# Scan and back stages: semaphore start biases and wait thresholds in the scan, and an extra peeled trip of the back stage's quad loop

A Trainium2 kernel in raw Bass, reviewed for correctness before it was run.

## The reference

~~~python
import numpy as np
import jax
import jax.numpy as jnp
def _softmax(x, axis=-1):
    return jax.nn.softmax(x, axis=axis)
def _gelu(x):
    return jax.nn.gelu(x, approximate=True)
def _silu(x):
    return jax.nn.silu(x)
def _sigmoid(x):
    return jax.nn.sigmoid(x)
def _layernorm(x, axis=-1, eps=1e-05):
    m = jnp.mean(x, axis=axis, keepdims=True)
    v = jnp.var(x, axis=axis, keepdims=True)
    return (x - m) / jnp.sqrt(v + eps)
def _scatter_add(tgt, idx, src, axis=0):
    return tgt.at[idx].add(src)
def _segment_sum(src, seg, n):
    return jax.ops.segment_sum(src, seg, n)
kernel_name = 'mk_cond_resid_d2_seqx_r2_4241dc'
def setup_inputs(seed: int=0):
    np.random.seed(seed)
    _w = jnp.asarray
    def _rec_inputs():
        import jax
        import jax.numpy as jnp
        _rk = jax.random.key(seed)
        x = -0.0003929 + 0.9999 * jax.random.normal(jax.random.fold_in(_rk, 1), (64, 128, 512), jnp.float32)
        _lenS = 128 - jax.random.randint(jax.random.fold_in(_rk, 7), (64,), 0, max(1, 128 // 4) + 1, jnp.int32)
        _lenS2 = 128 - jax.random.randint(jax.random.fold_in(_rk, 8), (64,), 0, max(1, 128 // 4) + 1, jnp.int32)
        cond_2048 = 0.00782532 + 1.00527 * jax.random.normal(jax.random.fold_in(_rk, 11), (64, 1024), jnp.float32)
        return (x, cond_2048)
    x, cond_2048 = _rec_inputs()
    def _L0_cond_setup():
        import jax, jax.numpy as jnp
        import numpy as np
        B, S, D_MODEL, D_INNER, D_STATE = (4, 2048, 512, 1024, 16)
        key = jax.random.key(seed)
        ks = jax.random.split(key, 12)
        inp = {'x': jax.random.normal(ks[0], (B, S, D_MODEL), jnp.float32), 't_emb': jax.random.normal(ks[1], (B, D_INNER), jnp.float32), 'W_in': jax.random.normal(ks[2], (2 * D_INNER, D_MODEL), jnp.float32) * 0.02, 'W_conv': jax.random.normal(ks[3], (D_INNER, 1, 4), jnp.float32) * 0.1, 'b_conv': jnp.zeros((D_INNER,), jnp.float32), 'ln_g': jnp.ones((D_INNER,), jnp.float32), 'ln_b': jnp.zeros((D_INNER,), jnp.float32), 'W_xproj': jax.random.normal(ks[4], (3 * D_STATE, D_INNER), jnp.float32) * 0.02, 'W_dt': jax.random.normal(ks[5], (D_STATE, D_STATE), jnp.float32) * 0.01, 'b_dt': jax.random.uniform(ks[6], (D_STATE,), jnp.float32) * 0.1, 'A_log': jax.random.normal(ks[7], (D_STATE,), jnp.float32) * 0.1, 'D': jnp.ones((D_INNER,), jnp.float32) * 0.1, 'W_out': jax.random.normal(ks[8], (D_MODEL, D_INNER), jnp.float32) * 0.02}
        return inp
    _L0_cond_all = _L0_cond_setup()
    _L0_cond_in = {k: v for k, v in _L0_cond_all.items() if k in ('W_in', 'W_conv', 'b_conv', 'ln_g', 'ln_b', 'W_xproj', 'W_dt', 'b_dt', 'A_log', 'D', 'W_out')}
    del _L0_cond_all
    def _L1_cond_setup():
        import jax, jax.numpy as jnp
        import numpy as np
        EPS_IN = 1e-05
        EPS_DM = 1e-08
        def _dcoef(weight, style):
            return jax.lax.rsqrt(jnp.einsum('oi,bi->bo', jnp.square(weight), jnp.square(style)) + EPS_DM)
        key = jax.random.key(seed)
        ks = jax.random.split(key, 7)
        B, S, H = (8, 512, 512)
        lim = 1.0 / np.sqrt(H)
        u = lambda k, shp: jax.random.uniform(k, shp, jnp.float32, -lim, lim)
        return {'x': jax.random.normal(ks[0], (B, S, H), jnp.float32), 'q_weight': u(ks[1], (H, H)), 'k_weight': u(ks[2], (H, H)), 'v_weight': u(ks[3], (H, H)), 'w_weight': u(ks[4], (H, H)), 'u_weight': u(ks[5], (H, H)), 'styles': jax.random.normal(ks[6], (B, 2 * H), jnp.float32) * 0.5 + 1.0, 'num_heads': 16}
    _L1_cond_all = _L1_cond_setup()
    _L1_cond_in = {k: v for k, v in _L1_cond_all.items() if k in ('q_weight', 'k_weight', 'v_weight', 'w_weight', 'u_weight')}
    del _L1_cond_all
    return {'x': x, 'cond_2048': cond_2048, 'L0_cond_W_in': _L0_cond_in['W_in'], 'L0_cond_W_conv': _L0_cond_in['W_conv'], 'L0_cond_b_conv': _L0_cond_in['b_conv'], 'L0_cond_ln_g': _L0_cond_in['ln_g'], 'L0_cond_ln_b': _L0_cond_in['ln_b'], 'L0_cond_W_xproj': _L0_cond_in['W_xproj'], 'L0_cond_W_dt': _L0_cond_in['W_dt'], 'L0_cond_b_dt': _L0_cond_in['b_dt'], 'L0_cond_A_log': _L0_cond_in['A_log'], 'L0_cond_D': _L0_cond_in['D'], 'L0_cond_W_out': _L0_cond_in['W_out'], 'L1_cond_q_weight': _L1_cond_in['q_weight'], 'L1_cond_k_weight': _L1_cond_in['k_weight'], 'L1_cond_v_weight': _L1_cond_in['v_weight'], 'L1_cond_w_weight': _L1_cond_in['w_weight'], 'L1_cond_u_weight': _L1_cond_in['u_weight']}
def reference(x, cond_2048, L0_cond_W_in, L0_cond_W_conv, L0_cond_b_conv, L0_cond_ln_g, L0_cond_ln_b, L0_cond_W_xproj, L0_cond_W_dt, L0_cond_b_dt, L0_cond_A_log, L0_cond_D, L0_cond_W_out, L1_cond_q_weight, L1_cond_k_weight, L1_cond_v_weight, L1_cond_w_weight, L1_cond_u_weight):
    import jax
    import jax.numpy as jnp
    def _L0_cond_ref(x, t_emb, W_in, W_conv, b_conv, ln_g, ln_b, W_xproj, W_dt, b_dt, A_log, D, W_out):
        import jax, jax.numpy as jnp
        import numpy as np
        B, S, D_MODEL, D_INNER, D_STATE = (4, 2048, 512, 1024, 16)
        d_inner = W_conv.shape[0]
        d_state = A_log.shape[0]
        xr, gate = jnp.split(x @ W_in.T, 2, axis=-1)
        xr = xr + t_emb[:, None, :]
        xc = jax.lax.conv_general_dilated(xr.transpose(0, 2, 1), W_conv, (1,), [(3, 0)], feature_group_count=d_inner, dimension_numbers=('NCH', 'OIH', 'NCH')) + b_conv[None, :, None]
        xc = jax.nn.silu(xc).transpose(0, 2, 1)
        mu = xc.mean(-1, keepdims=True)
        var = xc.var(-1, keepdims=True)
        xn = (xc - mu) / jnp.sqrt(var + 1e-05) * ln_g + ln_b
        Bm, Cm, dt = jnp.split(xn @ W_xproj.T, 3, axis=-1)
        dt = jnp.tanh(dt @ W_dt.T + b_dt) * 0.01
        A = -jnp.tanh(A_log)
        Ad = 1.0 + dt * A
        Bd = Bm * jnp.minimum(jnp.linalg.norm(xn, axis=-1, keepdims=True), 1.0)
        h0 = jnp.zeros((xn.shape[0], d_state, d_inner), xn.dtype)
        def step(h, inputs):
            ad, bd, xt, ct = inputs
            h = jnp.clip(h * ad[:, :, None] + bd[:, :, None] * xt[:, None, :], -10.0, 10.0)
            yt = jnp.einsum('bd,bdh->bh', ct, h)
            return (h, yt)
        _, ys = jax.lax.scan(step, h0, (Ad.transpose(1, 0, 2), Bd.transpose(1, 0, 2), xn.transpose(1, 0, 2), Cm.transpose(1, 0, 2)))
        y = ys.transpose(1, 0, 2) + D * xn
        return y * jax.nn.silu(gate) @ W_out.T
    def _L1_cond_ref(x, q_weight, k_weight, v_weight, w_weight, u_weight, styles, num_heads):
        import jax, jax.numpy as jnp
        import numpy as np
        EPS_IN = 1e-05
        EPS_DM = 1e-08
        def _dcoef(weight, style):
            return jax.lax.rsqrt(jnp.einsum('oi,bi->bo', jnp.square(weight), jnp.square(style)) + EPS_DM)
        B, S, H = x.shape
        nh = num_heads
        d = H // nh
        scale = jnp.asarray(d, x.dtype) ** (-0.5)
        s1 = styles[:, :H]
        s2 = styles[:, H:]
        x = x * s1[:, None, :]
        mu = jnp.mean(x, axis=-1, keepdims=True)
        var = jnp.mean(jnp.square(x - mu), axis=-1, keepdims=True)
        x = (x - mu) * jax.lax.rsqrt(var + EPS_IN)
        q_dc = _dcoef(q_weight, s1)
        k_dc = _dcoef(k_weight, s1)
        v_dc = _dcoef(v_weight, s1)
        w_dc = _dcoef(w_weight, s2)
        u_dc = _dcoef(u_weight, s2)
        def heads(t):
            return t.reshape(B, S, nh, d).transpose(0, 2, 1, 3)
        q = heads(jnp.einsum('bsh,oh->bso', x, q_weight) * q_dc[:, None, :])
        k = heads(jnp.einsum('bsh,oh->bso', x, k_weight) * k_dc[:, None, :])
        v_flat = jnp.einsum('bsh,oh->bso', x, v_weight) * v_dc[:, None, :] * s2[:, None, :]
        skip = v_flat
        v = heads(v_flat)
        attn = jnp.einsum('bhqd,bhkd->bhqk', q, k) * scale
        attn = jax.nn.softmax(attn, axis=-1)
        out = jnp.einsum('bhqk,bhkd->bhqd', attn, v).transpose(0, 2, 1, 3).reshape(B, S, H)
        out = jnp.einsum('bsh,oh->bso', out, w_weight) * w_dc[:, None, :]
        skip = jnp.einsum('bsh,oh->bso', skip, u_weight) * u_dc[:, None, :]
        return out + skip
    x = x + _L0_cond_ref(x, cond_2048, L0_cond_W_in, L0_cond_W_conv, L0_cond_b_conv, L0_cond_ln_g, L0_cond_ln_b, L0_cond_W_xproj, L0_cond_W_dt, L0_cond_b_dt, L0_cond_A_log, L0_cond_D, L0_cond_W_out)
    x = x + _L1_cond_ref(x, L1_cond_q_weight, L1_cond_k_weight, L1_cond_v_weight, L1_cond_w_weight, L1_cond_u_weight, cond_2048, 16)
    return x
_drawn_inputs = setup_inputs
def setup_inputs(seed=0):
    import zlib
    import numpy as np
    out = dict(_drawn_inputs(seed))
    spreads = {'L0_cond_b_conv': (0.0, 0.1),
     'L0_cond_ln_g': (1.0, 0.2),
     'L0_cond_ln_b': (0.0, 0.1),
     'L0_cond_D': (0.10000000149011612, 0.6)}
    factors = {'L0_cond_W_dt': 34.311, 'L0_cond_b_dt': 27.143, 'L0_cond_A_log': 8.0}
    for name, (base, spread) in spreads.items():
        noise = np.random.default_rng([zlib.crc32(name.encode()), seed]).standard_normal(out[name].shape)
        drawn = base * np.exp(spread * noise) if base else spread * noise
        out[name] = jnp.asarray(drawn.astype(out[name].dtype))
    for name, factor in factors.items():
        out[name] = (out[name] * factor).astype(out[name].dtype)
    return out
~~~

## The kernel before

This version passed the check below.

Parts that the change does not touch are left out, as marked.

~~~python
from contextlib import ExitStack
import concourse.bass as bass
from concourse import mybir
F32 = mybir.dt.float32
BF16 = mybir.dt.bfloat16
ALU = mybir.AluOpType
ACT = mybir.ActivationFunctionType
AX_X = mybir.AxisListType.X
P = 128
NB, S, D, DI, NS = 64, 128, 512, 1024, 16
NP = 3 * NS
NQ = NB // 4
KC, DC = D // P, DI // P
GB = P // NS
NG = NB // GB
HALF = NB // 2
GH = NG // 2
TB = 8
NTB = S // TB
PAIRS = [(0, 0), (0, 1), (0, 2), (1, 0), (1, 1), (2, 0)]
KR = GB * len(PAIRS)
NH, HD = 16, 32
LN_EPS, DC_EPS = 1e-5, 1e-8
CLIP = 10.0
class Memory:
    def __init__(self, nc, ctx, prefix):
        self.nc, self.ctx, self.prefix = nc, ctx, prefix
    def sb(self, name, shape, dtype=F32):
        return self.ctx.enter_context(self.nc.sbuf_tensor(self.prefix + name, shape, dtype))
    def ps(self, name, shape):
        return self.ctx.enter_context(self.nc.psum_tensor(self.prefix + name, shape, F32))
    def sem(self, name):
        return self.ctx.enter_context(self.nc.semaphore(self.prefix + name))
def reached(engine, semaphore, value):
    if not (isinstance(value, int) and value <= 0):
        engine.wait_ge(semaphore, value)
def over(ap, shape):
    return ap.to_broadcast(shape)
def coefficients(nc, d, k):
    with ExitStack() as ctx:
        m = Memory(nc, ctx, "co_")
        weight = m.sb("weight", [P, 2, KC, D])
# ... lines 43 to 117 left out
def front(nc, d, k):
    with ExitStack() as ctx:
        m = Memory(nc, ctx, "fr_")
        win = m.sb("win", [P, KC, DI])
# ... lines 122 to 148 left out
        block = ctx.enter_context(nc.Block())
        def quads(engine, step):
            step(0, 0, True, False, False)
            step(1, 1, True, True, False)
            with engine.Fori(0, NQ // 2 - 2) as j:
                step(2 * j + 2, 0, True, True, True)
                step(2 * j + 3, 1, True, True, True)
            step(NQ - 2, 0, True, True, True)
            step(NQ - 1, 1, True, True, True)
            step(NQ, 0, False, True, True)
        @block.sync
        def _(sp):
# ... lines 161 to 173 left out
            def step(q, par, main, nat, late):
                if main:
                    reached(sp, xr_ready, DC * q)
                    if not (isinstance(q, int) and q == NQ - 1):
                        sp.dma_start(xT[:, 1 - par], d["xT"][bass.ds(q + 1, 1)].rearrange("o p c n -> (o p) c n")).then_inc(x_loaded[1 - par], 16)
                for b in range(4):
# ... lines 180 to 320 left out
            split(NB - 1, 1, 1, 3)
        @block.gpsimd
        def _(pool):
            pool.wait_ge(consts, 64)
            def gains(n, u):
                pool.wait_ge(xhat_ready, n + 1)
                nc.gpsimd.tensor_tensor(xn[:, u], xn[:, u], rows[:, 0], ALU.mult).then_inc(xn_step, 1)
                pool.wait_ge(xn_step, n + 1)
                nc.gpsimd.tensor_tensor(xn[:, u], xn[:, u], rows[:, 1], ALU.add).then_inc(xn_ready, 1)
                pool.wait_ge(xn_ready, n + 1)
                reached(pool, dx_out[u], 8 * n - 8 * u)
                nc.gpsimd.tensor_tensor(dx[:, u], xn[:, u], rows[:, 2], ALU.mult).then_inc(dx_ready, 1)
            def step(q, par, main, nat, late):
                for b in range(4):
                    if nat:
                        n = 4 * q + b - 4
                        pool.wait_ge(mom_ready, n + 1)
                        if b == 0:
                            reached(pool, taken, q - 2)
                        nc.gpsimd.tensor_tensor(stats[:, 1 - par, b, 0:1], var[:, b % 2], k["powers"][:, 0:1], ALU.pow).then_inc(rs_step, 1)
                        pool.wait_ge(rs_step, 2 * n + 1)
                        nc.gpsimd.tensor_tensor(stats[:, 1 - par, b, 1:2], moments[:, b % 2, 0:1], stats[:, 1 - par, b, 0:1], ALU.mult).then_inc(rs_step, 1)
                        pool.wait_ge(rs_step, 2 * n + 2)
                        nc.gpsimd.tensor_tensor(stats[:, 1 - par, b, 1:2], stats[:, 1 - par, b, 1:2], k["powers"][:, 2:3], ALU.mult).then_inc(rs_ready, 1)
                        gains(n, b % 2)
            quads(pool, step)
def projections(nc, d, k):
    with ExitStack() as ctx:
        m = Memory(nc, ctx, "pr_")
        shift = m.sb("shift", [P, NB, NP])
        norm = m.sb("norm", [P, NB])
        half = m.sb("half", [P, NB])
        b_all = m.sb("b_all", [P, NB, NS])
        b_rest = m.sb("b_rest", [P, 2, NB, NS])
        b_parts = m.sb("b_parts", [P, 3, NB * NS], BF16)
        c_all = m.sb("c_all", [P, NB * NS])
        dt_all = m.sb("dt_all", [P, NB * NS])
        dtT = m.sb("dtT", [P, NG * S])
        chunks = m.sb("chunks", [P, 2, NTB, 2, GH, TB])
        minus_a = m.sb("minus_a", [P, 1])
        cT_ps, dtT_ps, dt_ps = m.ps("cT_ps", [P, NG, S]), m.ps("dtT_ps", [P, NG, S]), m.ps("dt_ps", [P, NG * S])
        sem = m.sem
        dve, capped, rooted, tanh_a, b_out, turned_c, turned_dt = (sem("dve"), sem("capped"), sem("rooted"), sem("tanh_a"), sem("b_out"),
                                                                  sem("turned_c"), sem("turned_dt"))
        dtT_ready, dt_ready, tanh_ready, chunks_ready, chunk_out, split, natural = (sem("dtT_ready"), sem("dt_ready"), sem("tanh_ready"),
            sem("chunks_ready"), sem("chunk_out"), sem("split"), sem("natural"))
        block = ctx.enter_context(nc.Block())
        proj, stats, fold = k["proj"], k["stats"], k["fold"]
        @block.vector
        def _(dv):
            done = 0
            def chained(op):
                nonlocal done
                done += 1
                op.then_inc(dve, 1)
                dv.wait_ge(dve, done)
            nc.vector.tensor_scalar(norm[:], stats[:, :, 2], 1.0, None, ALU.min).then_inc(capped, 1)
            chained(nc.vector.tensor_tensor(proj[:], proj[:], over(stats[:, :, 0:1], [P, NB, NP]), ALU.mult))
            chained(nc.vector.tensor_tensor(shift[:], over(stats[:, :, 1:2], [P, NB, NP]),
                                            over(fold[:, 0].unsqueeze(1), [P, NB, NP]), ALU.mult))
            chained(nc.vector.tensor_tensor(proj[:], proj[:], shift[:], ALU.add))
            chained(nc.vector.tensor_tensor(proj[:], proj[:], over(fold[:, 1].unsqueeze(1), [P, NB, NP]), ALU.add))
            nc.vector.tensor_copy(dt_all[:].rearrange("p (b s) -> p b s", s=NS), proj[:, :, 2 * NS:NP]).then_inc(natural, 1)
            nc.vector.tensor_copy(c_all[:].rearrange("p (b s) -> p b s", s=NS), proj[:, :, NS:2 * NS]).then_inc(natural, 1)
            dv.wait_ge(rooted, 1)
            chained(nc.vector.tensor_tensor(b_all[:], proj[:, :, 0:NS], over(half[:].unsqueeze(2), [P, NB, NS]), ALU.mult))
            flat = b_all[:].rearrange("p b s -> p (b s)")
            for i in range(3):
                rest = flat if i == 0 else b_rest[:, i - 1].rearrange("p b s -> p (b s)")
                op = nc.vector.tensor_copy(b_parts[:, i], rest)
                if i == 2:
                    op.then_inc(split, 1)
                else:
                    chained(op)
                    chained(nc.vector.tensor_tensor(b_rest[:, i].rearrange("p b s -> p (b s)"), rest, b_parts[:, i], ALU.subtract))
            dv.wait_ge(turned_dt, 1)
            nc.vector.tensor_copy(dtT[:], dtT_ps[:].rearrange("p g t -> p (g t)")).then_inc(dtT_ready, 1)
            dv.wait_ge(turned_c, 1)
            for g in range(NG):
                nc.vector.tensor_copy(chunks[:, g // GH, :, 1, g % GH], cT_ps[:, g].rearrange("p (n t) -> p n t", t=TB))
            dv.wait_ge(tanh_a, 1)
            chained(nc.vector.tensor_scalar(minus_a[:], k["alog"][:], -0.01, None, ALU.mult))
            dv.wait_ge(tanh_ready, 2)
            for g in range(NG):
                op = nc.vector.tensor_scalar(chunks[:, g // GH, :, 0, g % GH], dtT[:, g * S:(g + 1) * S].rearrange("p (n t) -> p n t", t=TB),
                                             minus_a[:], 1.0, ALU.mult, ALU.add)
            chained(op)
            nc.vector.memset(chunks[:, :, 0, 0, :, 0:1], 0.0).then_inc(chunks_ready, 1)
        @block.gpsimd
        def _(pool):
            pool.wait_ge(capped, 1)
            nc.gpsimd.tensor_tensor(half[:], norm[:], over(k["powers"][:, 1:2], [P, NB]), ALU.pow).then_inc(rooted, 1)
        @block.tensor
        def _(pe):
            for i, (src, ps, turned) in enumerate(((dt_all, dtT_ps, turned_dt), (c_all, cT_ps, turned_c))):
                pe.wait_ge(natural, i + 1)
                for g in range(NG):
                    mm = pe.transpose(ps[:, g], src[:, g * P:(g + 1) * P], k["ident"][:])
                mm.then_inc(turned, 1)
            pe.wait_ge(dtT_ready, 1)
            for i in range(2):
                pe.matmul(dt_ps[:, i * 512:(i + 1) * 512], k["blockdt"][:], dtT[:, i * 512:(i + 1) * 512],
                          start=True, stop=True).then_inc(dt_ready, 1)
        @block.scalar
        def _(act):
            nc.scalar.activation(k["alog"][:], k["alog"][:], ACT.Tanh).then_inc(tanh_a, 1)
            act.wait_ge(dt_ready, 2)
            for i in range(2):
                nc.scalar.activation(dtT[:, i * 512:(i + 1) * 512], dt_ps[:, i * 512:(i + 1) * 512], ACT.Tanh,
                                     bias=k["bdt"][:]).then_inc(tanh_ready, 1)
        @block.sync
        def _(sp):
            sp.wait_ge(split, 1)
            for i in range(3):
                sp.dma_start(d["bparts"][i].rearrange("g t c -> t g c"), b_parts[:, i].rearrange("t (g c) -> t g c", c=P)).then_inc(b_out, 16)
            sp.wait_ge(chunks_ready, 1)
            for h in range(2):
                sp.dma_start(d["chunks"][h].rearrange("n p c -> p n c"), chunks[:, h].rearrange("p n a g t -> p n (a g t)")).then_inc(chunk_out, 16)
            sp.wait_ge(b_out, 48)
            sp.wait_ge(chunk_out, 32)
def scan(nc, d, k):
    with ExitStack() as ctx:
        m = Memory(nc, ctx, "sc_")
        x_rows = m.sb("x_rows", [KR, 2, GH, TB * 512], BF16)
        b_rows = m.sb("b_rows", [KR, 2, GH, TB, P], BF16)
        mask = m.sb("mask", [KR, P], BF16)
        ac = m.sb("ac", [P, 2, 2, GH, TB])
        c_cols = m.sb("c_cols", [P, 2, GH, TB, 32])
        state = m.sb("state", [P, 2, GH, 512])
        raw = m.sb("raw", [P, GH, 512])
        dx = m.sb("dx", [P, 2, 2, 512])
        y = m.sb("y", [P, 2, 512])
        bx_ps = [m.ps(f"bx_ps{g}", [P, 512]) for g in range(GH)]
        y_ps = [m.ps(f"y_ps{i}", [P, 512]) for i in range(2)]
        sem = m.sem
        x_loaded, b_loaded, ac_loaded, dx_loaded = ([sem(f"{n}{i}") for i in range(2)] for n in ("x_loaded", "b_loaded", "ac_loaded", "dx_loaded"))
        b_masked, c_ready, bx_ready, raw_ready, clipped, y_done, y_added = (sem("b_masked"), sem("c_ready"), sem("bx_ready"),
            sem("raw_ready"), sem("clipped"), sem("y_done"), sem("y_added"))
        y_out = [sem("y_out0"), sem("y_out1")]
        mask_ready = sem("mask_ready")
        Y_BIAS, ADD_BIAS = TB, 2
        block = ctx.enter_context(nc.Block())
        def blocks(engine, step):
            for hb in range(2):
                with engine.Fori(0, 2) as dh:
                    with engine.Fori(0, NTB // 2) as j:
                        for par in range(2):
                            step(hb, dh, j, par, hb * 2 * NTB + dh * NTB + 2 * j + par)
        @block.sync
        def _(sp):
            def step(hb, dh, j, par, n):
                sp.wait_ge(y_done, TB * n)
                b0 = hb * HALF
                for i, (px, pb) in enumerate(PAIRS):
                    rows = slice(GB * i, GB * (i + 1))
                    src = d["xparts"][px, bass.ds(dh, 1), b0:b0 + HALF, bass.ds(2 * TB * j + TB * par, TB)]
                    sp.dma_start(x_rows[rows, par], src.rearrange("o (g b) t c -> (o b) g (t c)", b=GB)).then_inc(x_loaded[par], 16)
                    src = d["bparts"][pb:pb + 1, hb * GH:(hb + 1) * GH, bass.ds(2 * TB * j + TB * par, TB)]
                    sp.dma_start(b_rows[rows, par].rearrange("b g t c -> b g (t c)"),
                                 over(src.rearrange("o g t c -> o g (t c)"), [GB, GH, TB * P])).then_inc(b_loaded[par], 16)
                sp.dma_start(ac[:, par].rearrange("p a g t -> p (a g t)"),
                             d["chunks"][hb, bass.ds(2 * j + par, 1)].rearrange("o p c -> (o p) c")).then_inc(ac_loaded[par], 16)
                sp.wait_ge(y_added, 2 * n)
                for u in range(2):
                    src = d["dx"][b0:b0 + HALF, bass.ds(2 * TB * j + TB * par + 4 * u, 4), bass.ds(512 * dh, 512)]
                    sp.dma_start(dx[:, par, u], src).then_inc(dx_loaded[par], 16)
            blocks(sp, step)
        @block.gpsimd
        def _(pool):
            pool.wait_ge(mask_ready, 1)
            def step(hb, dh, j, par, n):
                jj = hb * NTB + dh * (NTB // 2) + j
                pool.wait_ge(b_loaded[par], 96 * jj + 96)
                for g in range(GH):
                    op = nc.gpsimd.tensor_tensor(b_rows[:, par, g], b_rows[:, par, g], over(mask[:].unsqueeze(1), [KR, TB, P]), ALU.mult)
                op.then_inc(b_masked, 1)
                pool.wait_ge(ac_loaded[par], 16 * jj + 16)
                pool.wait_ge(y_done, TB * n)
                for g in range(GH):
                    for u in range(2):
                        op = nc.gpsimd.tensor_tensor(c_cols[:, par, g, 4 * u:4 * u + 4], k["head_mask"][:],
                                                     over(ac[:, par, 1, g, 4 * u:4 * u + 4].unsqueeze(2), [P, 4, 32]), ALU.mult)
                op.then_inc(c_ready, 1)
            blocks(pool, step)
        @block.tensor
        def _(pe):
            def step(hb, dh, j, par, n):
                jj = hb * NTB + dh * (NTB // 2) + j
                pe.wait_ge(x_loaded[par], 96 * jj + 96)
                pe.wait_ge(b_masked, n + 1)
                def drive(t):
                    for g in range(GH):
                        pe.wait_ge(raw_ready, GH * TB * n + GH * t + g + 1)
                        pe.matmul(bx_ps[g][:], b_rows[:, par, g, t], x_rows[:, par, g, t * 512:(t + 1) * 512],
                                  start=True, stop=True).then_inc(bx_ready, 1)
                def read(t):
                    if t % 4 == 0:
                        pe.wait_ge(y_added, 2 * n + t // 4 + 1)
                    pe.wait_ge(clipped, GH * TB * n + GH * (t + 1) + GH)
                    for g in range(GH):
                        mm = pe.matmul(y_ps[t // 4][32 * g:32 * g + 32, :], c_cols[:, par, g, t], state[:, t % 2, g],
                                       start=t % 4 == 0, stop=t % 4 == 3)
                    mm.then_inc(y_done, 1)
                drive(0)
                pe.wait_ge(c_ready, n + 1)
                for t in range(TB):
                    if t < TB - 1:
                        drive(t + 1)
                    read(t)
            blocks(pe, step)
        @block.vector
        def _(dv):
            nc.vector.memset(state[:, 0], 0.0).then_inc(y_done, Y_BIAS)
            nc.vector.memset(y[:], 0.0).then_inc(y_added, ADD_BIAS)
            nc.vector.memset(raw[:], 0.0).then_inc(raw_ready, GH)
            nc.vector.tensor_copy(mask[:], k["pick_mask"][:]).then_inc(mask_ready, 1)
            nc.vector.memset(state[:, 1], 0.0).then_inc(clipped, GH)
            def step(hb, dh, j, par, n):
                jj = hb * NTB + dh * (NTB // 2) + j
                dv.wait_ge(ac_loaded[par], 16 * jj + 16)
                def advance(t, g):
                    at = GH * TB * n + GH * t + g
                    dv.wait_ge(bx_ready, at + 1)
                    dv.wait_ge(clipped, at + 1)
                    nc.vector.scalar_tensor_tensor(out=raw[:, g], in0=state[:, (t + 1) % 2, g], scalar=ac[:, par, 0, g, t:t + 1],
                                                   in1=bx_ps[g][:], op0=ALU.mult, op1=ALU.add).then_inc(raw_ready, 1)
                def clip(t, g):
                    at = GH * TB * n + GH * t + g
                    dv.wait_ge(raw_ready, at + 1 + GH)
                    if g == 0:
                        dv.wait_ge(y_done, TB * n + t + Y_BIAS - 1)
                    nc.vector.tensor_scalar(state[:, t % 2, g], raw[:, g], CLIP, -CLIP, ALU.min, ALU.max).then_inc(clipped, 1)
                def add(u):
                    dv.wait_ge(y_done, TB * n + 4 * u + 4 + Y_BIAS)
                    dv.wait_ge(dx_loaded[par], 32 * jj + 32)
                    reached(dv, y_out[u], 16 * n)
                    nc.vector.tensor_tensor(y[:, u], y_ps[u][:], dx[:, par, u], ALU.add).then_inc(y_added, 1)
                for t in range(TB):
                    advance(t, 0)
                    for g in range(1, GH):
                        advance(t, g)
                        clip(t, g - 1)
                    clip(t, GH - 1)
                    if t == 4:
                        add(0)
                add(1)
            blocks(dv, step)
        @block.scalar
        def _(act):
            def step(hb, dh, j, par, n):
                b0 = hb * HALF
                for u in range(2):
                    act.wait_ge(y_added, 2 * n + u + 1 + ADD_BIAS)
                    dst = d["y"][b0:b0 + HALF, bass.ds(2 * TB * j + TB * par + 4 * u, 4), bass.ds(512 * dh, 512)]
                    act.dma_start(dst, y[:, u]).then_inc(y_out[u], 16)
            blocks(act, step)
            for u in range(2):
                act.wait_ge(y_out[u], 16 * 4 * NTB)
def back(nc, d, k):
    with ExitStack() as ctx:
        m = Memory(nc, ctx, "ba_")
        wgate, wout = m.sb("wgate", [P, KC, DI]), m.sb("wout", [P, DC, D])
        wq, wk, wv, ww, wu = (m.sb(n, [P, KC, D]) for n in ("wq", "wk", "wv", "ww", "wu"))
        xT = m.sb("xT", [P, KC, 4 * S])
        y = m.sb("y", [P, 4, DI])
        gate = m.sb("gate", [P, 2, 4 * S])
        z = m.sb("z", [P, DC, 4 * S])
        probs = z[:, 0:4]
        probsT = z[:, 4:8]
        x_in, style, xs = m.sb("x_in", [P, 2, D]), m.sb("style", [P, 2, D]), m.sb("xs", [P, 2, D])
        x2 = m.sb("x2", [P, 4, D])
        nT = m.sb("nT", [P, KC, 4 * S])
        qT, kT, vT, oT = (m.sb(n, [P, KC, 4 * S]) for n in ("qT", "kT", "vT", "oT"))
        v = m.sb("v", [P, 4, D])
        fu = m.sb("fu", [P, 4 * S])
        recip = m.sb("recip", [P, KC, S])
        result = m.sb("result", [P, 2, D])
        ones = m.sb("ones", [P, HD])
        scale = m.sb("scale", [P, 4, KC, 4])
        scale_wu = m.sb("scale_wu", [P, 2, KC, 4])
        bn, moments, var, norm = m.sb("bn", [P, 2, 6]), m.sb("moments", [P, 2, 2]), m.sb("var", [P, 2, 1]), m.sb("norm", [P, 2, 2])
        largest, pause = m.sb("largest", [P, 4, 4]), m.sb("pause", [P, 1])
        main = [m.ps(f"main{i}", [P, 512]) for i in range(2)]
        side = [m.ps(f"side{i}", [P, 4, S]) for i in range(2)]
        scores = m.ps("scores", [P, 4, 4, S])
        names = """consts x_loaded y_loaded gate_ready silu_done yT_ready z_done wo_ready x2_done xs_ready bn_step mom_ready
            rs_step rs_ready n_ready nT_ready nT_copied v_ready v_copied vT_ready vT_done q_ready q_done k_ready k_copied s_ready
            max_done sub_done exp_done pT_ready pT_copied o_ready rec_done o_done w_ready u_ready fw_done fu_done f_done fT_ready
            out_done scaled ones_ready""".split()
        s = {n: m.sem(n) for n in names}
        xin_loaded, style_loaded, stored = ([m.sem(f"{n}{i}") for i in range(2)] for n in ("xin_loaded", "style_loaded", "stored"))
        block = ctx.enter_context(nc.Block())
        def quads(engine, step):
            step(0, True, False)
            with engine.Fori(1, NQ) as q:
                step(q, True, True)
            step(NQ, False, True)
        def quad_slice(q):
            return bass.ds(4 * q, 4)
        @block.sync
        def _(sp):
            for w, name in ((wout, "Wout"), (wq, "Wq"), (wk, "Wk"), (wv, "Wv"), (ww, "Ww"), (wu, "Wu")):
                sp.dma_start(w[:], d[name]).then_inc(s["consts"], 16)
            sp.dma_start(wgate[:], d["Win"][:, :, DI:2 * DI]).then_inc(s["consts"], 16)
            def step(q, now, before):
                if now:
                    reached(sp, s["gate_ready"], DC * q)
                    sp.dma_start(xT[:], d["xT"][bass.ds(q, 1)].rearrange("o p c n -> (o p) c n")).then_inc(s["x_loaded"], 16)
                    reached(sp, s["yT_ready"], DC * q)
                    sp.dma_start(y[:], d["y"][quad_slice(q)].rearrange("b t c -> t b c")).then_inc(s["y_loaded"], 16)
                    for b in range(4):
                        reached(sp, s["x2_done"], 4 * q + b - 1)
                        sp.dma_start(x_in[:, b % 2], d["x"][bass.ds(4 * q + b, 1)].rearrange("o t c -> (o t) c")).then_inc(xin_loaded[b % 2], 16)
                        reached(sp, s["xs_ready"], 4 * q + b - 1)
                        sp.dma_start(style[:, b % 2], over(d["style_rows"][bass.ds(4 * q + b, 1), 0:D], [P, D])).then_inc(style_loaded[b % 2], 16)
            quads(sp, step)
        @block.gpsimd
        def _(pool):
            def step(q, now, before):
                if now:
                    for b in range(4):
                        n, u = 4 * q + b, b % 2
                        pool.wait_ge(s["mom_ready"], n + 1)
                        reached(pool, s["n_ready"], n - 1)
                        nc.gpsimd.tensor_tensor(norm[:, u, 0:1], var[:, u], k["powers"][:, 0:1], ALU.pow).then_inc(s["rs_step"], 1)
                        pool.wait_ge(s["rs_step"], 2 * n + 1)
                        nc.gpsimd.tensor_tensor(norm[:, u, 1:2], moments[:, u, 0:1], norm[:, u, 0:1], ALU.mult).then_inc(s["rs_step"], 1)
                        pool.wait_ge(s["rs_step"], 2 * n + 2)
                        nc.gpsimd.tensor_tensor(norm[:, u, 1:2], norm[:, u, 1:2], k["powers"][:, 2:3], ALU.mult).then_inc(s["rs_ready"], 1)
                if before:
                    for b in range(4):
                        pool.wait_ge(s["out_done"], 4 * q - 3 + b)
                        pool.dma_start(d["out"][bass.ds(4 * q - 4 + b, 1)].rearrange("o t c -> (o t) c"), result[:, b % 2]).then_inc(stored[b % 2], 16)
            def ordered(q, now, before):
                step(q, False, before)
                step(q, now, False)
            quads(pool, ordered)
            for u in range(2):
                pool.wait_ge(stored[u], 16 * NB // 2)
        @block.tensor
        def _(pe):
            pe.wait_ge(s["consts"], 16 * 7)
            pe.wait_ge(s["ones_ready"], 1)
            def products(out, lhs, rhs, sem, chunks=KC):
                for c in range(chunks):
                    mm = pe.matmul(out, lhs(c), rhs(c), start=c == 0, stop=c == chunks - 1)
                mm.then_inc(s[sem], 1)
            def gate_chunk(q, c):
                reached(pe, s["silu_done"], DC * q + c - 1)
                products(main[c % 2][:], lambda i: wgate[:, i, c * P:(c + 1) * P], lambda i: xT[:, i], "gate_ready")
                reached(pe, s["z_done"], DC * q + c - 1)
                for b in range(4):
                    mm = pe.transpose(side[c % 2][:, b], y[:, b, c * P:(c + 1) * P], k["ident"][:])
                mm.then_inc(s["yT_ready"], 1)
            def last_products(q):
                reached(pe, s["o_done"], 4 * q)
                for c in range(KC):
                    reached(pe, s["fw_done"], 4 * q - 4 + c)
                    products(main[0][:], lambda i: ww[:, i, c * P:(c + 1) * P], lambda i: oT[:, i], "w_ready")
                    reached(pe, s["fu_done"], 4 * q - 4 + c)
                    products(main[1][:], lambda i: wu[:, i, c * P:(c + 1) * P], lambda i: vT[:, i], "u_ready")
                pe.wait_ge(s["f_done"], 4 * q)
                for b in range(4):
                    reached(pe, s["out_done"], 4 * q - 4 + b - 1 if b >= 2 else 0)
                    for c in range(KC):
                        mm = pe.transpose(main[b % 2][:, c * P:(c + 1) * P], nT[:, c, b * S:(b + 1) * S], k["ident"][:])
                    mm.then_inc(s["fT_ready"], 1)
            def turn_norm(q, b):
                pe.wait_ge(s["n_ready"], 4 * q + b + 1)
                reached(pe, s["nT_copied"], 4 * q + b - 1 if b >= 2 else 0)
                for c in range(KC):
                    mm = pe.transpose(side[b % 2][:, c], xs[:, b % 2, c * P:(c + 1) * P], k["ident"][:])
                mm.then_inc(s["nT_ready"], 1)
            def v_rows(q, b):
                pe.wait_ge(s["nT_copied"], 4 * q + b + 1)
                if b < 2:
                    pe.wait_ge(s["x2_done"], 4 * q + b + 3)
                else:
                    pe.wait_ge(s["v_copied"], 4 * q + b - 1)
                products(main[b % 2][:], lambda i: nT[:, i, b * S:(b + 1) * S], lambda i: wv[:, i], "v_ready")
            def turn_v(q, b):
                pe.wait_ge(s["v_copied"], 4 * q + b + 1)
                for c in range(KC):
                    mm = pe.transpose(scores[:, b, c], v[:, b, c * P:(c + 1) * P], k["ident"][:])
                mm.then_inc(s["vT_ready"], 1)
            def q_chunk(q, c):
                reached(pe, s["v_copied"], 4 * q + 4)
                reached(pe, s["q_done"], 4 * q + c - 1 if c >= 2 else 0)
                products(main[c % 2][:], lambda i: wq[:, i, c * P:(c + 1) * P], lambda i: nT[:, i], "q_ready")
            def k_chunk(q, c):
                pe.wait_ge(s["q_done"], 4 * q + min(c, 1) + 3)
                reached(pe, s["k_copied"], 4 * q + c - 1 if c >= 2 else 0)
                products(main[c % 2][:], lambda i: wk[:, i, c * P:(c + 1) * P], lambda i: nT[:, i], "k_ready")
            def score(q, b):
                if b == 0:
                    pe.wait_ge(s["vT_done"], 4 * q + 4)
                    pe.wait_ge(s["k_copied"], 4 * q + 4)
                reached(pe, s["sub_done"], 4 * q + b)
                for i in range(4):
                    for j in range(4):
                        r = slice(32 * j, 32 * j + 32)
                        mm = pe.matmul(scores[:, j, i], qT[r, i, b * S:(b + 1) * S], kT[r, i, b * S:(b + 1) * S], start=True, stop=True)
                mm.then_inc(s["s_ready"], 1)
            def turn_probs(q, b):
                pe.wait_ge(s["exp_done"], 4 * q + b + 1)
                for i in range(4):
                    if not (b == 0 and i < 2):
                        pe.wait_ge(s["pT_copied"], 16 * q + 4 * b + i - 1)
                    for j in range(4):
                        mm = pe.transpose(main[i % 2][:, j * P:(j + 1) * P], probs[:, j, i * S:(i + 1) * S], k["ident"][:])
                    mm.then_inc(s["pT_ready"], 1)
            def mix(q, b):
                pe.wait_ge(s["pT_copied"], 16 * q + 4 * b + 4)
                if b == 0:
                    pe.wait_ge(s["nT_copied"], 4 * q + 4)
                else:
                    pe.wait_ge(s["o_done"], 4 * q + b)
                for i in range(4):
                    for out, lhs in ((side[0], None), (side[1], ones)):
                        for j in range(4):
                            h = 4 * i + j
                            mm = pe.matmul(out[32 * j:32 * j + 32, i], ones[:] if lhs is not None else v[:, b, h * HD:(h + 1) * HD],
                                           probsT[:, i, j * S:(j + 1) * S], start=True, stop=True)
                mm.then_inc(s["o_ready"], 1)
            def step(q, now, before):
                if now:
                    pe.wait_ge(s["x_loaded"], 16 * q + 16)
                    pe.wait_ge(s["y_loaded"], 16 * q + 16)
                    reached(pe, s["pT_copied"], 16 * q)
                    reached(pe, s["o_done"], 4 * q)
                    for c in range(DC):
                        gate_chunk(q, c)
                    pe.wait_ge(s["silu_done"], DC * q + DC)
                if before:
                    last_products(q)
# ... lines 756 to 927 left out
def program(nc, d):
    with ExitStack() as ctx:
        m = Memory(nc, ctx, "")
        k = {"ident": m.sb("ident", [P, P]), "powers": m.sb("powers", [P, 3]), "scales": m.sb("scales", [P, 4, KC, NB])}
        with ExitStack() as ctx2:
            m = Memory(nc, ctx2, "")
            k["head_mask"] = m.sb("head_mask", [P, 4, 32])
            k["pick_mask"] = m.sb("pick_mask", [KR, P])
            with ExitStack() as ctx3:
                m = Memory(nc, ctx3, "")
                for name, shape in (("temb", [P, DC, NB]), ("conv_w", [P, DC, 4]), ("conv_b", [P, DC]), ("bdt", [P, 1]), ("alog", [P, 1]),
# ... lines 939 to 946 left out
def kernel(x, cond_2048, L0_cond_W_in, L0_cond_W_conv, L0_cond_b_conv, L0_cond_ln_g, L0_cond_ln_b, L0_cond_W_xproj, L0_cond_W_dt,
           L0_cond_b_dt, L0_cond_A_log, L0_cond_D, L0_cond_W_out, L1_cond_q_weight, L1_cond_k_weight, L1_cond_v_weight,
           L1_cond_w_weight, L1_cond_u_weight):
    import concourse.bacc as bacc
    import numpy as np
    from concourse.bass_utils import run_bass_kernel_spmd
    def chunked(a):
# ... lines 954 to 964 left out
    arrays = {
        "x": x,
        "xT": x.reshape(NQ, 4, S, KC, P).transpose(0, 4, 3, 1, 2).reshape(NQ, P, KC, 4 * S),
        "temb": chunked(np.asarray(cond_2048).T),
        "style_rows": cond_2048,
# ... lines 970 to 979 left out
        "b_dt": np.tile(np.asarray(L0_cond_b_dt), GB).reshape(P, 1),
        "A_log": np.tile(np.asarray(L0_cond_A_log), GB).reshape(P, 1),
# ... lines 982 to 993 left out
    for name, a in arrays.items():
        a = np.ascontiguousarray(a)
        fed[f"in_{name}"] = a
        d[name] = nc.dram_tensor(f"in_{name}", a.shape, mybir.dt.from_np(a.dtype), kind="ExternalInput").ap()
    d["xparts"] = nc.dram_tensor("xparts", (3, 2, NB, S, 512), BF16, kind="Internal").ap()
    d["bparts"] = nc.dram_tensor("bparts", (3, NG, S, P), BF16, kind="Internal").ap()
    d["chunks"] = nc.dram_tensor("chunks", (2, NTB, P, 2 * GH * TB), F32, kind="Internal").ap()
    d["dx"] = nc.dram_tensor("dx", (NB, S, DI), F32, kind="Internal").ap()
    d["y"] = nc.dram_tensor("y", (NB, S, DI), F32, kind="Internal").ap()
    d["out"] = nc.dram_tensor("out", (NB, S, D), F32, kind="ExternalOutput").ap()
# ... lines 1004 to 1007 left out
~~~

## The change

In `scan` and `back`, the change makes register-valued semaphore waits ask for a positive count from the first loop trip. In `scan`, the starting credits of `y_done` and `y_added` rise by one with their thresholds. Both `y_out` semaphores receive a starting credit of 16 from small vector memsets, so the vector engine can wait on them unconditionally. In `back`, trip 1 is peeled, so zero thresholds there are Python integers that `reached` drops, and the `Fori` starts at 2.

~~~diff
--- before.py
+++ after.py
@@ -457,9 +457,9 @@
         b_masked, c_ready, bx_ready, raw_ready, clipped, y_done, y_added = (sem("b_masked"), sem("c_ready"), sem("bx_ready"),
             sem("raw_ready"), sem("clipped"), sem("y_done"), sem("y_added"))
         y_out = [sem("y_out0"), sem("y_out1")]
         mask_ready = sem("mask_ready")
-        Y_BIAS, ADD_BIAS = TB, 2
+        Y_BIAS, ADD_BIAS, OUT_BIAS = TB + 1, 3, 16
         block = ctx.enter_context(nc.Block())
         def blocks(engine, step):
             for hb in range(2):
                 with engine.Fori(0, 2) as dh:
@@ -468,9 +468,9 @@
                             step(hb, dh, j, par, hb * 2 * NTB + dh * NTB + 2 * j + par)
         @block.sync
         def _(sp):
             def step(hb, dh, j, par, n):
-                sp.wait_ge(y_done, TB * n)
+                sp.wait_ge(y_done, TB * n + 1)
                 b0 = hb * HALF
                 for i, (px, pb) in enumerate(PAIRS):
                     rows = slice(GB * i, GB * (i + 1))
                     src = d["xparts"][px, bass.ds(dh, 1), b0:b0 + HALF, bass.ds(2 * TB * j + TB * par, TB)]
@@ -479,9 +479,9 @@
                     sp.dma_start(b_rows[rows, par].rearrange("b g t c -> b g (t c)"),
                                  over(src.rearrange("o g t c -> o g (t c)"), [GB, GH, TB * P])).then_inc(b_loaded[par], 16)
                 sp.dma_start(ac[:, par].rearrange("p a g t -> p (a g t)"),
                              d["chunks"][hb, bass.ds(2 * j + par, 1)].rearrange("o p c -> (o p) c")).then_inc(ac_loaded[par], 16)
-                sp.wait_ge(y_added, 2 * n)
+                sp.wait_ge(y_added, 2 * n + 1)
                 for u in range(2):
                     src = d["dx"][b0:b0 + HALF, bass.ds(2 * TB * j + TB * par + 4 * u, 4), bass.ds(512 * dh, 512)]
                     sp.dma_start(dx[:, par, u], src).then_inc(dx_loaded[par], 16)
             blocks(sp, step)
@@ -494,9 +494,9 @@
                 for g in range(GH):
                     op = nc.gpsimd.tensor_tensor(b_rows[:, par, g], b_rows[:, par, g], over(mask[:].unsqueeze(1), [KR, TB, P]), ALU.mult)
                 op.then_inc(b_masked, 1)
                 pool.wait_ge(ac_loaded[par], 16 * jj + 16)
-                pool.wait_ge(y_done, TB * n)
+                pool.wait_ge(y_done, TB * n + 1)
                 for g in range(GH):
                     for u in range(2):
                         op = nc.gpsimd.tensor_tensor(c_cols[:, par, g, 4 * u:4 * u + 4], k["head_mask"][:],
                                                      over(ac[:, par, 1, g, 4 * u:4 * u + 4].unsqueeze(2), [P, 4, 32]), ALU.mult)
@@ -514,9 +514,9 @@
                         pe.matmul(bx_ps[g][:], b_rows[:, par, g, t], x_rows[:, par, g, t * 512:(t + 1) * 512],
                                   start=True, stop=True).then_inc(bx_ready, 1)
                 def read(t):
                     if t % 4 == 0:
-                        pe.wait_ge(y_added, 2 * n + t // 4 + 1)
+                        pe.wait_ge(y_added, 2 * n + t // 4 + 2)
                     pe.wait_ge(clipped, GH * TB * n + GH * (t + 1) + GH)
                     for g in range(GH):
                         mm = pe.matmul(y_ps[t // 4][32 * g:32 * g + 32, :], c_cols[:, par, g, t], state[:, t % 2, g],
                                        start=t % 4 == 0, stop=t % 4 == 3)
@@ -531,8 +531,10 @@
         @block.vector
         def _(dv):
             nc.vector.memset(state[:, 0], 0.0).then_inc(y_done, Y_BIAS)
             nc.vector.memset(y[:], 0.0).then_inc(y_added, ADD_BIAS)
+            for u in range(2):
+                nc.vector.memset(raw[:, u], 0.0).then_inc(y_out[u], OUT_BIAS)
             nc.vector.memset(raw[:], 0.0).then_inc(raw_ready, GH)
             nc.vector.tensor_copy(mask[:], k["pick_mask"][:]).then_inc(mask_ready, 1)
             nc.vector.memset(state[:, 1], 0.0).then_inc(clipped, GH)
             def step(hb, dh, j, par, n):
@@ -552,9 +554,9 @@
                     nc.vector.tensor_scalar(state[:, t % 2, g], raw[:, g], CLIP, -CLIP, ALU.min, ALU.max).then_inc(clipped, 1)
                 def add(u):
                     dv.wait_ge(y_done, TB * n + 4 * u + 4 + Y_BIAS)
                     dv.wait_ge(dx_loaded[par], 32 * jj + 32)
-                    reached(dv, y_out[u], 16 * n)
+                    dv.wait_ge(y_out[u], 16 * n + OUT_BIAS)
                     nc.vector.tensor_tensor(y[:, u], y_ps[u][:], dx[:, par, u], ALU.add).then_inc(y_added, 1)
                 for t in range(TB):
                     advance(t, 0)
                     for g in range(1, GH):
@@ -574,9 +576,9 @@
                     dst = d["y"][b0:b0 + HALF, bass.ds(2 * TB * j + TB * par + 4 * u, 4), bass.ds(512 * dh, 512)]
                     act.dma_start(dst, y[:, u]).then_inc(y_out[u], 16)
             blocks(act, step)
             for u in range(2):
-                act.wait_ge(y_out[u], 16 * 4 * NTB)
+                act.wait_ge(y_out[u], 16 * 4 * NTB + OUT_BIAS)
 def back(nc, d, k):
     with ExitStack() as ctx:
         m = Memory(nc, ctx, "ba_")
         wgate, wout = m.sb("wgate", [P, KC, DI]), m.sb("wout", [P, DC, D])
@@ -611,9 +613,10 @@
         xin_loaded, style_loaded, stored = ([m.sem(f"{n}{i}") for i in range(2)] for n in ("xin_loaded", "style_loaded", "stored"))
         block = ctx.enter_context(nc.Block())
         def quads(engine, step):
             step(0, True, False)
-            with engine.Fori(1, NQ) as q:
+            step(1, True, True)
+            with engine.Fori(2, NQ) as q:
                 step(q, True, True)
             step(NQ, False, True)
         def quad_slice(q):
             return bass.ds(4 * q, 4)
~~~

## The check

The check is the build for the chip, then a run in the instruction-level simulator with its race detector on. The run must end, and the outputs must be finite and agree with the reference within bounds. The ways it can end:

A. it passes
B. a data race: two accesses to the same memory (SBUF, PSUM or DRAM) that nothing orders, a PSUM bank conflict among them
C. a semaphore race: a wait that different increments can meet, or an increment or clear that is not ordered with a wait and can change what the wait sees
D. deadlock or hang: instructions wait on each other for ever, whether the build finds the cycle, the simulator stops, or the run times out
E. NaN or inf turns up in an output or on the way
F. wrong values: finite, but they differ from the reference by more than the check allows
G. a read of memory that was never written or still holds another tile's data, or an access out of bounds
H. the build refuses the kernel: no space, an operand or instruction that the hardware rules do not allow, or a check of the builder such as low-precision accumulation
I. the chip stops the program with an error

## The review, before the run

**Scan, `y_done`.** The credit goes from 8 to 9. Sync and GpSimd now wait for `TB * n + 1`, so 9 + reads >= 8n + 1 gives reads >= 8(n-1). Block n-2 is finished before its `par` slot of `x_rows`, `b_rows`, `ac` and `c_cols` is rewritten, as before. The vector waits contain `Y_BIAS` and shift with it. At n=0, t=0 `clip` asks for 8 and has 9. At t=2 it asks for 10, which needs `read(0)`.

**Scan, `y_added`.** The credit goes from 2 to 3.
- Sync waits for `2 * n + 1`, so adds >= 2(n-1) protects `dx[:, par]`.
- PE waits for `2 * n + t // 4 + 2`, so adds >= 2n + u - 1, which is the previous block's `add(u)` on `y_ps[u]`.
- ACT uses `ADD_BIAS` and follows it.

All thresholds equal the old ones, and no wait cycle is added because the credits come from memsets without waits.

**Scan, `y_out`.** Each semaphore gets 16 from a memset and 64 stores of 16, for a total of 1040. The last wait is `16 * 4 * NTB + OUT_BIAS` = 1024 + 16. `add(u)` waits for 16n + 16, so n stores have landed before `y[:, u]` is overwritten. Store n is issued only after add n, so at most one store per semaphore is in flight. The credit precedes add 0 and hence the first DMA, so a partial DMA count cannot stand in for it.

One oddity remains. The Trainium skill's page "DMA: Bandwidth & Descriptors" advises a dedicated semaphore that is 0 at first DMA use, and this one starts at 16. The arithmetic is sound, but a tool check could object.

**Scan, `raw`.** The credit carriers are new writes:
- `nc.vector.memset(raw[:, u], 0.0).then_inc(y_out[u], OUT_BIAS)` for u = 0, 1
- `nc.vector.memset(raw[:], 0.0).then_inc(raw_ready, GH)` directly behind them

`raw` is [128, 4, 512]. The last memset covers slots 0 to 3 and therefore rewrites both slots just written. No vector wait on `y_out` stands between them; the first is in `add(0)`, much later. Only issue order on one engine separates the writes.

The rest of the visible code does not rely on issue order for overlapping vector writes. `projections` puts `chained(op)`, an increment and a wait, between the strided writes of `chunks` and the memset over part of them. The old start-up memsets touched disjoint regions: `state[:, 0]`, `y`, `raw`, `state[:, 1]`. The Trainium skill's page "VectorE: DVE Perf Modes" says the drain between vector operations is no data-visibility fence, though its measurements concern read-after-write. All three memsets write zeros, so the values cannot be wrong. A detector that requires a completed wait between overlapping writes would still report them. PE accumulations into one bank run without waits, but that is no proof for plain vector writes.

Later uses of `raw` are ordered. PE and `clip` wait for `raw_ready`, and `advance` waits for `bx_ready` and `clipped`.

**Back.** `step(1, True, True)` followed by `Fori(2, NQ)` runs quads 1 to 15 once each, then `step(NQ, False, True)`. With integer q=1, `4 * q - 4 + c` at c=0 is 0 and `reached` skips it; no earlier trip owes a count there. GpSimd waits for `out_done` >= 1 + b at q=1, and its store index is 0 + b. Integer arguments to `bass.ds` already occur at trips 0 and NQ. The visible stage has no trip parity, so starting at 2 is harmless. The omitted vector and scalar parts are called through the same `quads`.

**Other.** Shapes, dtypes, capacity and numerics are unchanged. No new uninitialised read appears.

The least trusted place is the back-to-back overlapping memsets of `raw`, a suspicion that no visible line closes.

Chances: A 0.37, B 0.49, C 0.05, D 0.02, E 0.01, F 0.01, G 0.01, H 0.03, I 0.01

Forecast: B

## The result

The version failed with a data race.

~~~text
RaceCondition: Single-core race (core 0)
WRITE(sc_raw) without proper synchronization with prior op WRITE(sc_raw) which is DVE instruction #1045, but this WRITE is only synchronized with DVE instructions through #1042.
Prior Instruction I-5084 : DVE Memset out=[dt.float32@sc_raw_set:[[2048, 128], [1, 512]]] mode=Const constant=0  update:S[sc_y_out0]+=16
Current Instruction I-5086 : DVE Memset out=[dt.float32@sc_raw_set:[[2048, 128], [1, 2048]]] mode=Const constant=0  update:S[sc_raw_ready]+=4
~~~

## The repair

A later version passed the same check. Against the failing version:

~~~diff
--- before.py
+++ after.py
@@ -528,19 +528,19 @@
                         drive(t + 1)
                     read(t)
             blocks(pe, step)
         @block.vector
         def _(dv):
             nc.vector.memset(state[:, 0], 0.0).then_inc(y_done, Y_BIAS)
             nc.vector.memset(y[:], 0.0).then_inc(y_added, ADD_BIAS)
             for u in range(2):
                 nc.vector.memset(raw[:, u], 0.0).then_inc(y_out[u], OUT_BIAS)
-            nc.vector.memset(raw[:], 0.0).then_inc(raw_ready, GH)
+            nc.vector.memset(raw[:, 2:GH], 0.0).then_inc(raw_ready, GH)
             nc.vector.tensor_copy(mask[:], k["pick_mask"][:]).then_inc(mask_ready, 1)
             nc.vector.memset(state[:, 1], 0.0).then_inc(clipped, GH)
             def step(hb, dh, j, par, n):
                 jj = hb * NTB + dh * (NTB // 2) + j
                 dv.wait_ge(ac_loaded[par], 16 * jj + 16)
                 def advance(t, g):
                     at = GH * TB * n + GH * t + g
                     dv.wait_ge(bx_ready, at + 1)
                     dv.wait_ge(clipped, at + 1)
~~~

## Why

The fault is in the start-up code of the vector block in `scan`. The change added a loop of two memsets to carry the new `y_out` credits:

`nc.vector.memset(raw[:, u], 0.0).then_inc(y_out[u], OUT_BIAS)`

The old line stayed directly behind it:

`nc.vector.memset(raw[:], 0.0).then_inc(raw_ready, GH)`

With NB = 64 and GB = 8, NG is 8 and GH is 4, so `raw` has four slots of 512 floats, 2048 per partition. The loop writes slot 0 and slot 1. The last memset writes all four, so it writes slots 0 and 1 a second time. Nothing in the vector stream between these instructions is a wait. The increments on `y_out[0]` and `y_out[1]` exist, but no vector wait reads them until `add(0)`.

The message names exactly this pair. The prior instruction writes `[[2048, 128], [1, 512]]` and adds 16 to `sc_y_out0`, which is the loop's u = 0 memset. The current one writes `[[2048, 128], [1, 2048]]` and adds 4 to `sc_raw_ready`, which is the full memset. The prior write is DVE instruction #1045, and the current one is known to follow DVE instructions only through #1042. If the numbers run without gaps, the memsets of `state[:, 0]` and `y` are #1043 and #1044, so #1042 is the last vector instruction before this block. The detector therefore takes no order from issue on the vector engine for two overlapping writes. It wants a wait or an explicit drain between them. The u = 1 memset overlaps in the same way; the run stopped at the first report, so that pair was not shown.

Before the change the start-up memsets of `state[:, 0]`, `y`, `raw` and `state[:, 1]` were disjoint. They needed no waits between them.

The repair changes one line: the last memset now writes `raw[:, 2:GH]`, slots 2 and 3. The three memsets cover slots 0, 1, and 2 to 3. Together they still clear all of `raw`, and no byte is written twice. This removes the conflict itself, because there is no second write left to order. The increments are the same as before, 16 on each `y_out` and GH on `raw_ready`, so no threshold had to move.

The narrower memset does not weaken any consumer. `advance(t, g)` writes `raw[:, g]` before `clip(t, g)` reads it, so the zeros are never used as data. The first `advance` waits for `clipped` >= 1, a count that first comes from the memset of `state[:, 1]`, issued after all three memsets of `raw`. PE's waits on `raw_ready` in the first `drive(0)` ask for 1 to 4, which the credit of 4 meets.

Everything else in the change has no part in the fault. The new biases of `y_done` and `y_added`, the starting credit of 16 on each `y_out`, the final wait with `OUT_BIAS`, and the peeled trip in `back` are all untouched by the repair, and the repaired version passed with them.

The evidence does not settle how the detector would have treated a wait placed between the memsets. A wait on both `y_out` semaphores for 16 before the full memset should also order the writes; not run.

## On a chip

Only the checker objects, as far as the code shows: all the overlapping writes store 0.0, so either order leaves the same bytes, and `advance` overwrites each slot before `clip` reads it. The Trainium skill's page "VectorE: DVE Perf Modes" measures stale read-after-write between vector instructions with no semaphore, but it gives no measurement of write-after-write, and no chip run is shown.

## The review in hindsight

The forecast was right, and it named the pair of instructions in the message. The deciding step was to read the credit carriers as writes and work out their extents: "The last memset covers slots 0 to 3 and therefore rewrites both slots just written." It then looked for a vector wait between them and found the first one on `y_out` only in `add(0)`.

Two comparisons in the visible code supported the stricter reading of the detector. `projections` puts a wait between the strided writes of `chunks` and the overlapping memset, and the old start-up memsets were disjoint. The review also separated values from ordering by noting that all three memsets write zeros, so it did not slide to wrong values.

Its smaller doubt, that a `y_out` semaphore starting at 16 might be refused, is closed by the repaired version, which keeps that credit and passed. The semaphore arithmetic it declared safe is likewise untouched by the repair.

## What to carry to other kernels

When an instruction is added only to carry a semaphore credit, check what memory it writes as carefully as what it increments. Two vector memsets of overlapping bytes were reported here for want of a wait between them, though they run on one engine and write equal values: the race detector took no order from issue alone. Giving each carrier its own disjoint slice, as the passing version does, removes the overlap among the carriers; the order against every other access to those bytes still has to be checked.
